# A change to a kernel

A Trainium2 kernel in raw Bass. Each change is traced through the code before it is run; then its result is given, and at the end why.

## The inputs

From the reference program:

~~~python
kernel_name = 'mk_seq_postln_d2_jaxref_r8_927d2f'
~~~

The reference program's inputs, by name, type and shape:

~~~text
L0_attn_x: float32 [4, 512, 256]
L0_attn_wq: float32 [256, 2048]
L0_attn_w_down: float32 [256, 128]
L0_attn_w_up: float32 [128, 4096]
L0_attn_wo: float32 [2048, 256]
L0_ffn_W_router: float32 [256, 8]
L0_ffn_W_gate: float32 [256, 688]
L0_ffn_W_up: float32 [256, 688]
L0_ffn_W_down: float32 [688, 256]
L0_ffn_sA_gate: float32 [256, 8]
L0_ffn_sB_gate: float32 [8, 688]
L0_ffn_sA_up: float32 [256, 8]
L0_ffn_sB_up: float32 [8, 688]
L0_ffn_sA_down: float32 [688, 8]
L0_ffn_sB_down: float32 [8, 256]
L0_ffn_A_gate: float32 [8, 256, 8]
L0_ffn_B_gate: float32 [8, 8, 688]
L0_ffn_A_up: float32 [8, 256, 8]
L0_ffn_B_up: float32 [8, 8, 688]
L0_ffn_A_down: float32 [8, 688, 8]
L0_ffn_B_down: float32 [8, 8, 256]
L0_ffn_expert_bias: float32 [8]
L1_attn_Wq: float32 [256, 2048]
L1_attn_Wk: float32 [256, 2048]
L1_attn_Wv: float32 [256, 2048]
L1_attn_Wo: float32 [2048, 256]
L1_attn_bo: float32 [256]
L1_ffn_gate_w: float32 [64, 256]
L1_ffn_w_gate: float32 [64, 256, 176]
L1_ffn_w_up: float32 [64, 256, 176]
L1_ffn_w_down: float32 [64, 176, 256]
L1_ffn_sw_gate: float32 [256, 352]
L1_ffn_sw_up: float32 [256, 352]
L1_ffn_sw_down: float32 [352, 256]
~~~

## The kernel

This version passes the check below. Parts that the changes do not touch are left out, as marked.

~~~python
from contextlib import ExitStack
import numpy as np
import concourse.bass as bass
from concourse import mybir
ALU = mybir.AluOpType
ACT = mybir.ActivationFunctionType
AX_X = mybir.AxisListType.X
F32 = mybir.dt.float32
F32R = mybir.dt.float32r
BF16 = mybir.dt.bfloat16
U32 = mybir.dt.uint32
P = 128
BATCH, T, D = 4, 512, 256
TOK = BATCH * T
TILES = TOK // P
TPB = T // P
KD = D // P
HEADS, DH = 16, 128
PAIRS = HEADS // 2
STEPS = 2 * BATCH
# ... lines 21 to 40 left out
MASKED = -1.0e30
ROPE_BASE = 10000.0
HALVES = ((0, 0), (0, 1), (1, 0))
def program(nc, io, out):
    ctx = ExitStack()
    with ctx:
        def sem(name):
            return ctx.enter_context(nc.semaphore(name))
        def wait_past(engine, signal, count):
            if not (isinstance(count, int) and count <= 0):
                engine.wait_ge(signal, count)
        ps = ctx.enter_context(nc.psum_tensor("ps", [P, 8, 512], F32))
        BS, BA, BW, BO = 0, 2, 4, 7
# ... lines 54 to 67 left out
        causal = place("causal", 74, [P, T], BF16)
# ... lines 69 to 75 left out
        U_low = place("U_low", 89, [P, HEADS, D], F32R)
        U_high = place("U_high", 174, [P, HEADS, D], F32R)
# ... lines 78 to 80 left out
        nm = place("nm", 153.25, [P, 2, TPB])
# ... lines 82 to 93 left out
        oT_high = place("oT_high", 172, [P, T], F32R)
        oT_low = place("oT_low", 197, [P, T], F32R)
# ... lines 96 to 100 left out
        dn_high = [place(f"dn_high{j}", at, [M0, FT0 // 2, D + NL], F32R) for j, at in enumerate((198.6875, 150))]
# ... lines 102 to 105 left out
        x1T = [[place(f"x1T{i}{h}", at + 4 * h, [P, KD, T], F32R) for h in range(2)] for i, at in enumerate((60, 102))]
# ... lines 107 to 110 left out
        hid_high = [place(f"hid_high{j}", at, [M0, 2, T], F32R) for j, at in enumerate((170, 186, 154))]
# ... lines 112 to 141 left out
        wk3_later = [place(f"wk3_later{h}", at, [P, CHUNKS - 1, KD, CH], F32R) for h, at in enumerate((190, 98))]
        x2T = [[place(f"x2T{b}{h}", at + 4 * h, [P, KD, T], F32R) for h in range(2)] for b, at in enumerate((60, 20, 28, 36))]
# ... lines 144 to 158 left out
        x3T = [[place(f"x3T{i}{h}", a, [P, KD, T], F32R) for h, a in enumerate(at)]
               for i, at in enumerate(((100, 117), (109, 113), (32, 36), (48, 52)))]
        rows = [place(f"rows{i}", at, [P, TPB, ROW]) for i, at in enumerate((61, 56, 104, 40))]
# ... lines 162 to 184 left out
        onehot = [place(f"onehot{h}", at, [P, TOK], F32R) for h, at in enumerate((32, 76))]
# ... lines 186 to 206 left out
        eg = [place(f"eg{i}", at, [P, 4, 2, 2, I1]) for i, at in enumerate(EXPERTS_AT)]
        ed = [place(f"ed{i}", at + 11, [IH, 4, 2, D]) for i, at in enumerate(EXPERTS_AT)]
# ... lines 209 to 221 left out
        olo_ready, olo_first = x_turned, KD * BATCH
# ... lines 223 to 227 left out
        scores_ready, negmax_ready, probs_ready = sem("scores_ready"), sem("negmax_ready"), sem("probs_ready")
        scores_seen = sem("scores_seen")
# ... lines 230 to 233 left out
        out_ready, acc_added, rinv_ready = sem("out_ready"), sem("acc_added"), sem("rinv_ready")
# ... lines 235 to 274 left out
        e_loaded_first = (16, 16, 16, 16, 32, 64)
        rows_stored = [sem("rows_stored"), rope_loaded, la_loaded, dn_loaded]
        rows_stored_first = (0, 16, 16 * 8, 16 * 13)
        dchain = sem("dchain")
        var_ready, rstd_ready = sem("var_ready"), sem("rstd_ready")
        x1_ready, x1_turned, x1hi_ready, x1lo_ready = sem("x1_ready"), sem("x1_turned"), sem("x1hi_ready"), sem("x1lo_ready")
        logits_ready, sig_ready, xa_ready, xa_turned = sem("logits_ready"), sem("sig_ready"), sem("xa_ready"), sem("xa_turned")
        xahi_ready, xalo_ready = sem("xahi_ready"), sem("xalo_ready")
        gate_ready, gated_ready, hid_ready = sem("gate_ready"), sem("gated_ready"), sem("hid_ready")
        down_ready, ha_ready, ha_turned, haT_ready, ffn_ready = (
            sem("down_ready"), sem("ha_ready"), sem("ha_turned"), sem("haT_ready"), sem("ffn_ready"))
        ffn_added = sem("ffn_added")
        hidhi_ready, hidhi_first = pt_copied, 4 * STEPS * PAIRS
        hidlo_ready, hidlo_first = ptlo_ready, 3 * STEPS * PAIRS
        x2_ready, x2hi_ready, x2lo_ready = sem("x2_ready"), sem("x2hi_ready"), sem("x2lo_ready")
        LOOK = 4
        PROJECTIONS = STEPS * PAIRS
        x_dram = io["L0_attn_x"].rearrange("b (i p) d -> b p i d", p=P)
        out_dram = out.rearrange("b (i p) d -> b p i d", p=P)
        wq_dram = io["L0_attn_wq"].rearrange("(k p) n -> p k n", p=P)
        wup_dram = io["L0_attn_w_up"].rearrange("p (h w d) -> p h w d", w=2, d=DH)
        wo_dram = io["L0_attn_wo"].rearrange("(h p) n -> p h n", p=DH)
        def gate_banks(b, m):
            return (5, 6) if m != 1 else (4, 7) if b < 2 else (2, 7)
        def x3_bank(b, k):
            return (1, 5)[k] if b < 2 else k
        def gate_buffer(b, m):
            return gated4[1 if b < 2 and m == 1 else 0]
        def shared_bank(b, h):
            return 7 if h else 4 if b < 2 else 2
        SCATTERED = GROUPS - 2
        last_banks = ((5, 6), (0, 1), (3, 4), (2, 7))
        down_dram = io["L1_ffn_w_down"].rearrange("x (p k) n -> p x (k n)", k=2)
        def wait_rows(engine, b):
            engine.wait_ge(rows_stored[b], rows_stored_first[b] + (48 if b == 0 else 32))
        def wait_gathered(engine, quarters):
            for q in quarters:
                engine.wait_ge(gathered[q], 16 * (GROUPS // 4))
        w0_pieces = [([h[:, k, w, :] for h in gu], gu_in[:, k, w, :]) for k in range(KD) for w in range(2)]
        w0_pieces.insert(2, ([h[:] for h in la], la_in[:]))
        w0_pieces.append(([h[:] for h in lb], lb_in[:]))
        w0_hi_at = {4: (0, 1), 5: (2, 3, 4), 6: (5,)}
        w0_lo_at = {5: (0, 1), 6: (2,), 7: (3, 4, 5)}
        def x1_bank(b):
            return 4 if b else BA
# ... lines 320 to 326 stand in the diff
            for b in range(BATCH):
                sp.dma_start(acc[:, b * TPB:(b + 1) * TPB, :], x_dram[b]).then_inc(x_in[b], 16)
            def load_pair(g):
                wait_past(sp, wq_lo, g)
                sp.dma_start(wq_in[:], wq_dram[:, :, bass.ds(g * (2 * DH), 2 * DH)]).then_inc(wq_loaded, 16)
                wait_past(sp, wk_lo, g)
                sp.dma_start(wk_in[:].rearrange("p (h d) -> p h d", h=2),
                             wup_dram[:, bass.ds(g * 2, 2), 0, :]).then_inc(wk_loaded, 16)
            load_pair(0)
            sp.dma_start(rope[:], io["rope"].rearrange("w p t -> p w t")).then_inc(rope_loaded, 16)
            sp.dma_start(wv[:], wup_dram[:, :, 1, :]).then_inc(wvo_loaded, 16)
            sp.dma_start(wo[:], wo_dram).then_inc(wvo_loaded, 16)
            with sp.Fori(1, PAIRS) as g:
                load_pair(g)
            sp.wait_ge(out_ready, 2 * STEPS * (PAIRS - 2))
            for w, name in enumerate(("gate", "up")):
                sp.dma_start(gu_in[:, :, w, :], io["L0_ffn_W_" + name].rearrange("(k p) n -> p k n", p=P)).then_inc(gu_loaded, 16)
            def load_small():
                for w, name in enumerate(("gate", "up")):
                    sp.dma_start(lb_in[0:R0, w, :], io["L0_ffn_sB_" + name]).then_inc(lb_loaded, 16)
                    sp.dma_start(lb_in[R0:NL, w, :], io["L0_ffn_B_" + name].rearrange("e r n -> (e r) n")).then_inc(lb_loaded, 16)
                sp.dma_start(la_in[:, :, 0:E0], io["L0_ffn_W_router"].rearrange("(k p) n -> p k n", p=P)).then_inc(la_loaded, 16)
                for w, name in enumerate(("gate", "up")):
                    at = E0 + w * NL
                    sp.dma_start(la_in[:, :, at:at + R0], io["L0_ffn_sA_" + name].rearrange("(k p) n -> p k n", p=P)).then_inc(la_loaded, 16)
                    for k in range(KD):
                        sp.dma_start(la_in[:, k, at + R0:at + NL].rearrange("p (e r) -> p e r", r=R0),
                                     io["L0_ffn_A_" + name].rearrange("e (k p) r -> k p e r", p=P)[k]).then_inc(la_loaded, 16)
            for lo, hi, size in ((0, 4, 115), (4, 6, 114)):
                inner = slice(F0S[lo][0], F0S[hi - 1][0] + size)
                sp.dma_start(dn[0:size, lo:hi, 0:D],
                             io["L0_ffn_W_down"][inner, :].rearrange("(i p) n -> p i n", p=size)).then_inc(dn_loaded, 16)
                sp.dma_start(dn[0:size, lo:hi, D:D + R0],
                             io["L0_ffn_sA_down"][inner, :].rearrange("(i p) n -> p i n", p=size)).then_inc(dn_loaded, 16)
                for i in range(lo, hi):
                    sp.dma_start(dn[0:size, i, D + R0:D + NL].rearrange("p (e r) -> p e r", r=R0),
                                 io["L0_ffn_A_down"][:, F0S[i][0]:F0S[i][0] + size, :].rearrange("e p r -> p e r")).then_inc(dn_loaded, 16)
            sp.dma_start(ebias[:], io["L0_ffn_expert_bias"].rearrange("(a e) -> a e", a=1).broadcast_to([P, E0])).then_inc(la_loaded, 16)
            w3 = {n: io["L1_attn_W" + n].rearrange("(k p) n -> p k n", p=P) for n in "qkv"}
            wo3_dram = io["L1_attn_Wo"].rearrange("(j p) n -> p j n", p=P)
            sp.wait_ge(roped, 4 * STEPS * PAIRS)
            load_small()
            sp.dma_start(bo_sb[:], io["L1_attn_bo"].rearrange("(a e) -> a e", a=1).broadcast_to([P, D])).then_inc(dn_loaded, 16)
            sp.wait_ge(acc_added, 4 * STEPS * PAIRS)
            sp.dma_start(ldn[0:R0, :], io["L0_ffn_sB_down"]).then_inc(dn_loaded, 16)
            sp.dma_start(ldn[R0:NL, :], io["L0_ffn_B_down"].rearrange("e r n -> (e r) n")).then_inc(dn_loaded, 16)
            def load_chunk(c):
                cols = bass.ds(c * CH, CH)
# ... lines 375 to 380 left out
                sp.dma_start(wo3_in[:], wo3_dram[:, bass.ds(c * PPC, PPC), :]).then_inc(wo3_loaded, 16)
                wait_past(sp, wk3_ready, c)
                sp.dma_start(wk3_in[:], w3["k"][:, :, cols]).then_inc(wk3_loaded, 16)
            def load_key_sums(n, half):
                sp.wait_ge(ks_stored, 16 * n + 16)
                if not (isinstance(n, int) and n < 2):
# ... lines 387 to 401 left out
            for w, name in enumerate(("gate", "up")):
# ... lines 403 to 407 left out
            def load_hidden(s):
                i = s % RING
                for w, name in enumerate(("gate", "up")):
# ... lines 411 to 451 left out
        def _(pool):
            nc.gpsimd.memset(ident[:], 0.0).then_inc(zeroed, 1)
            nc.gpsimd.memset(causal[:], 0.0).then_inc(zeroed, 1)
# ... lines 455 to 461 left out
            nc.gpsimd.affine_select(out=causal[:, T - P:T], in_=causal[:, T - P:T], compare_op=ALU.is_ge, fill=MASKED, base=0,
                                    pattern=[[-1, P]], channel_multiplier=1).then_inc(consts_ready, 1)
            def rotate(dst, b, idx, parity, scores_before):
                pool.wait_ge(products_ready, 2 * idx + 2)
                if scores_before is not None:
                    pool.wait_ge(scores_ready, scores_before)
                byc, bys = prod[parity]
                for h in range(2):
# ... lines 470 to 472 left out
                    nc.gpsimd.tensor_tensor(dst[64:128, h, b, :], bys[r, 0, :], byc[r, 1, :],
                                            ALU.add).then_inc(roped, 1)
# ... lines 475 to 477 left out
            def u_rest(j, turned):
                pool.wait_ge(roped, 4 * turned)
                pool.wait_ge(uhi_ready, uhi_first + j + 1)
                nc.gpsimd.tensor_tensor(U_low[:, 2 * j:2 * j + 2, :], U[:, 2 * j:2 * j + 2, :],
                                        U_high[:, 2 * j:2 * j + 2, :].bitcast(F32), ALU.subtract).then_inc(ulo_ready, 1)
# ... lines 483 to 487 left out
            def pair(g, first, last):
                for n in range(STEPS - LOOK if last else STEPS):
                    b = (n + LOOK) // 2 % BATCH
                    if last and n == 2:
                        pool.wait_ge(roped, 4 * (g * STEPS + LOOK + n))
                        root(1)
                        pool.wait_ge(rstd_ready, 1)
                    before = g * (4 * STEPS) + 4 * (2 * (n // 2) - 2)
                    if first and n < STEPS - LOOK:
                        before = None
                    rotate((qT, kT)[n % 2], b, g * STEPS + (LOOK + n), n % 2, before)
# ... lines 499 to 516 left out
            pool.wait_ge(acc_added, 4 * STEPS * PAIRS)
# ... lines 518 to 533 left out
            def halve_wk3(c, between=None):
                pool.wait_ge(wk3_loaded, 16 * c + 16)
                if isinstance(c, int) and c == 0:
                    o = [w[:] for w in wk3_first]
                else:
                    o = [w[:, bass.ds(c - 1, 1), :, :].rearrange("p c k n -> p (c k) n") for w in wk3_later]
# ... lines 540 to 638 left out
            for s in range(GROUPS):
                nc.gpsimd.indirect_dma_start(out=xg[:, s, :], out_offset=None, in_=rows_dram,
                                             in_offset=bass.IndirectOffsetOnAxis(ap=gidx[:, s:s + 1], axis=0)).then_inc(gathered[s // 4], 16)
            pool.wait_ge(sidx_ready, 1)
            for s in range(SCATTERED):
# ... lines 644 to 650 left out
                nc.gpsimd.indirect_dma_start(out=sums_dram, out_offset=bass.IndirectOffsetOnAxis(ap=sidx[:, s:s + 1], axis=0),
                                             in_=xg[:, s, 0:D], in_offset=None, compute_op=ALU.add).then_inc(scattered, 16)
# ... lines 653 to 655 left out
        def _(act):
            def copy(o, i):
                return nc.scalar.activation(o, i, ACT.Copy)
            def split_wq(g):
                act.wait_ge(wq_loaded, 16 * g + 16)
                nc.scalar.activation(wq[0][:], wq_in[:], ACT.Copy, scale=SCALE).then_inc(wq_hi, 1)
# ... lines 662 to 671 left out
            def u_high(j):
                act.wait_ge(u_copied, 8 + j)
                copy(U_high[:, 2 * j:2 * j + 2, :], U[:, 2 * j:2 * j + 2, :]).then_inc(uhi_ready, 1)
# ... lines 675 to 714 left out
            def step(g, n, first, last):
                s = g * STEPS + n
                start = first and n == 0
                hh = n % 2
                def exps(i):
                    act.wait_ge(negmax_ready, 4 * s + i + 1)
# ... lines 721 to 723 left out
                    nc.scalar.activation(probs[hh][:, off:off + (i + 1) * P], ps[:, BS + i % 2, 0:(i + 1) * P], ACT.Exp,
                                         bias=nm[:, hh, i:i + 1], scale=-1.0,
                                         accum_out=rs[:, hh, i:i + 1]).then_inc(probs_ready, 1)
                exps(0)
                exps(1)
                if not start:
                    act.wait_ge(pv_done, s)
                    copy(oT_high[:], ps[:, BO, :]).then_inc(ot_copied, 1)
# ... lines 732 to 742 left out
                copy(pT[:, 0, 0:2 * P], ps[:, BW + 2, 0:2 * P])
                copy(pT[:, 1, P:2 * P], ps[:, BW + 2, 2 * P:3 * P]).then_inc(pt_copied, 1)
                act.wait_ge(transposed, 3 * s + 2)
                copy(pT[:, :, 2 * P:3 * P], ps[:, BW, 0:3 * P].rearrange("p (k q) -> p k q", q=P)).then_inc(pt_copied, 1)
                act.wait_ge(transposed, 3 * s + 3)
                copy(pT[:, :, 3 * P:4 * P], ps[:, BW + 1, 0:3 * P].rearrange("p (k q) -> p k q", q=P)).then_inc(pt_copied, 1)
                copy(pT_end[:], ps[:, BW + 1, 3 * P:4 * P]).then_inc(pt_copied, 1)
# ... lines 750 to 755 left out
            def pair(g, first, last):
                for n in range(STEPS):
# ... lines 758 to 778 left out
            def x2_rows(b):
                act.wait_ge(x2_ready, b * TPB + TPB)
                t = bass.ds(b * TPB, TPB)
                copy(x2[0][:, t, 0:D - 1], acc[:, t, 0:D - 1]).then_inc(x2hi_ready, 1)
            def dn_halves(j):
                act.wait_ge(dn_loaded, 13 * 16)
                if j:
                    act.wait_ge(acc_added, 4 * STEPS * PAIRS)
# ... lines 787 to 791 left out
            def ffn0(b, last):
                for m, (f, size) in enumerate(F0S):
# ... lines 794 to 816 left out
            act.wait_ge(pv_done, STEPS * PAIRS)
            copy(oT_high[:], ps[:, BO, :]).then_inc(ot_copied, 1)
# ... lines 819 to 823 left out
            def keys(n, p, bank=1):
                act.wait_ge(k_ready, 4 * n + (p + 1))
                if p == 0 and not (isinstance(n, int) and n == 0):
                    act.wait_ge(g_ready, 2 * n)
                relu(k3[0][:, p, :], ps[:, bank, :]).then_inc(khi_ready, 1)
            def grams(n, half):
                for k in (1, 0):
                    act.wait_ge(g_ready, 2 * n + (2 - k))
                    if k == 1 and not (isinstance(n, int) and n == 0):
# ... lines 833 to 838 left out
            def turned(u):
                act.wait_ge(qt_ready, u + 1)
                if not (isinstance(u, int) and u == 0):
# ... lines 842 to 900 left out
            def exps4(b):
                act.wait_ge(nmx4_ready, b + 1)
                for i in range(TPB):
                    nc.scalar.activation(e4[:, i, :], ps[:, 2, i * E1:(i + 1) * E1], ACT.Exp, bias=nmx4[:, i:i + 1],
                                         accum_out=sm4[:, i:i + 1]).then_inc(exp4, 1)
# ... lines 906 to 953 left out
            def outputs4(s):
# ... lines 955 to 963 left out
                nc.scalar.activation(y_in[s % 2][:], ps[:, 3, 0:D], ACT.Copy, scale=wslot[:, s:s + 1]).then_inc(y_scaled, 1)
# ... lines 965 to 985 left out
            for b in range(BATCH - 1):
                act.wait_ge(shift_ready, b + 1)
                for t in range(b * TPB, b * TPB + TPB):
                    nc.scalar.activation(fin[:, t, :], fin[:, t, :], ACT.Identity, bias=shift16[:, t:t + 1],
                                         scale=rstd16[:, t:t + 1]).then_inc(out_done, 1)
        @block.vector
        def _(dve):
# ... lines 993 to 1001 left out
            def o_rest(s):
                dve.wait_ge(ot_copied, s + 1)
                rest(oT_low[:], ps[:, BO, :], oT_high[:]).then_inc(olo_ready, 1)
            def products(idx, parity, early, between=None):
# ... lines 1006 to 1008 left out
                for w in range(2):
                    if w and between is not None:
# ... lines 1011 to 1014 left out
                for k in range(KD):
                    dve.wait_ge(xhi_ready, 2 * b + k + 1)
                    rest(xT[1][:, k, b * T:(b + 1) * T], ps[:, 2 * b + k, :],
                         xT[0][:, k, b * T:(b + 1) * T]).then_inc(xlo_ready, 1)
            def c_rests(b):
                dve.wait_ge(chi_ready, b + 1)
                rest(cT[1][:, b * T:(b + 1) * T], ps[:, b, :], cT[0][:, b * T:(b + 1) * T]).then_inc(clo_ready, 1)
            x_rests(0)
            dve.wait_ge(wd_hi, 1)
            rest(wd[1][:], wd_in[:], wd[0][:]).then_inc(wd_lo, 1)
            x_rests(1)
            x_rests(2)
            c_rests(0)
            x_rests(3)
            for b in range(1, BATCH):
                c_rests(b)
            split_wq(0)
            split_wk(0)
            for b in range(BATCH):
                dve.wait_ge(ctok_ready, b + 1)
                rest(c_tok[1][:, b, :, :], ps[:, 4 + b, 0:(TPB - 1) * P].rearrange("p (i l) -> p i l", i=TPB - 1),
                     c_tok[0][:, b, :, :]).then_inc(clo_ready, 1)
            dve.wait_ge(rope_loaded, 16)
            dve.wait_ge(consts_ready, 5)
            for idx in range(LOOK - 1):
                products(idx, idx % 2, idx < 2)
            done = [0, 0]
            def link(ins):
                done[1] += 1
                return ins.then_inc(dchain, 1)
            def settle():
                dve.wait_ge(dchain, done[0] + done[1])
            def settle_by_memset():
                settle()
                nc.vector.memset(scratch[:], 0.0)
            def tiles(b):
                return [acc[:, bass.ds(b * TPB + i, 1), :] for i in range(TPB)]
            def statistics(tiles, n):
                nc.vector.memset(scratch[:], 0.0)
                for i, a in enumerate(tiles):
                    link(nc.vector.bn_stats(stat[:, i, :], a))
                settle_by_memset()
                for i in range(len(tiles)):
                    link(nc.vector.bn_aggr(meanvar[:, i, :], stat[:, i, :]))
                settle()
# ... lines 1060 to 1082 stand in the diff
                nc.vector.reciprocal(rinv[:, hh, :], rs[:, hh, :]).then_inc(rinv_ready, 1)
                dve.wait_ge(pt_copied, 4 * s + 1)
                rest(pT_low[:, 0, 0:2 * P], ps[:, BW + 2, 0:2 * P], pT[:, 0, 0:2 * P])
                rest(pT_low[:, 1, P:2 * P], ps[:, BW + 2, 2 * P:3 * P], pT[:, 1, P:2 * P]).then_inc(ptlo_ready, 1)
                for i in (2, 3):
# ... lines 1088 to 1093 stand in the diff
                    split_wk(g + 1)
                if last:
                    if n == 2:
                        dve.wait_ge(acc_added, 4 * s)
                        statistics(tiles(0), None)
                    if n == 3:
                        dve.wait_ge(rstd_ready, 1)
                        for i, a in enumerate(tiles(0)):
                            nc.vector.tensor_scalar(a, a, meanvar[:, i, 0:1], rstd[:, i:i + 1],
                                                    ALU.subtract, ALU.mult).then_inc(x1_ready, 1)
                    if n == 6:
                        x1_rests(0)
                    if n in w0_lo_at:
                        for m in w0_lo_at[n]:
                            halves, whole = w0_pieces[m]
                            dve.wait_ge(w0_hi, w0_first + m + 1)
                            rest(halves[1], whole, halves[0]).then_inc(w0_lo, 1)
            def x1_rests(b):
                for k in range(KD):
                    dve.wait_ge(x1hi_ready, b * KD + (k + 1))
                    rest(x1T[b % 2][1][:, k, :], ps[:, x1_bank(b) + k, :], x1T[b % 2][0][:, k, :]).then_inc(x1lo_ready, 1)
# ... lines 1115 to 1131 stand in the diff
            pair(PAIRS - 1, False, True)
            def norm1(b):
                statistics(tiles(b), 2 * b)
                dve.wait_ge(x1_turned, 2 * b)
                for i, a in enumerate(tiles(b)):
                    nc.vector.tensor_scalar(x1s[:, i, :], a, meanvar[:, i, 0:1], rstd[:, i:i + 1],
                                            ALU.subtract, ALU.mult).then_inc(x1_ready, 1)
                for i, a in enumerate(tiles(b)):
                    link(nc.vector.tensor_scalar(a, a, meanvar[:, i, 0:1], rstd[:, i:i + 1], ALU.subtract, ALU.mult))
            def route0(b):
                bank = logits_bank(b)
                dve.wait_ge(sig_ready, b + 1)
                link(nc.vector.tensor_tensor(biased[:], sig[:], ebias[:].rearrange("p (a e) -> p a e", a=1).broadcast_to([P, TPB, E0]),
                                             ALU.add))
                settle_by_memset()
                for i in range(TPB):
                    link(nc.vector.max(top8[:, i, :], biased[:, i, :]))
                settle_by_memset()
                for i in range(TPB):
                    link(nc.vector.max_index(topi[:, i, :], top8[:, i, :], biased[:, i, :]))
                settle()
                link(nc.vector.tensor_copy(topf[:], topi[:]))
                settle()
                for n, o in enumerate((one0, one1)):
                    link(nc.vector.tensor_tensor(o[:], iota8[:, 0:E0].rearrange("p (a e) -> p a e", a=1).broadcast_to([P, TPB, E0]),
                                                 topf[:, :, n:n + 1].broadcast_to([P, TPB, E0]), ALU.is_equal))
                settle()
                link(nc.vector.tensor_tensor(one0[:], one0[:], one1[:], ALU.add))
                settle()
                link(nc.vector.tensor_tensor(picked[:], one0[:], sig[:], ALU.mult))
                settle()
                link(nc.vector.tensor_reduce(den[:], picked[:], AX_X, ALU.add))
                settle()
                link(nc.vector.tensor_scalar(den[:], den[:], 1e-8, float(R0), ALU.add, ALU.mult))
                settle()
                link(nc.vector.reciprocal(den[:], den[:]))
                settle()
                link(nc.vector.tensor_tensor(wnext[:, :, 1:1 + E0], picked[:],
                                             den[:].rearrange("p (i a) -> p i a", a=1).broadcast_to([P, TPB, E0]), ALU.mult))
                settle()
                for i in range(TPB):
                    w = wnext[:, i:i + 1, :].rearrange("p a (e r) -> p a e r", r=1).broadcast_to([P, 2, 1 + E0, R0])
                    nc.vector.tensor_tensor(
                        xa[:, i, :].rearrange("p (w e r) -> p w e r", w=2, r=R0),
                        ps[:, bank + i // 2, (i % 2) * NA + E0:(i % 2 + 1) * NA].rearrange("p (w e r) -> p w e r", w=2, r=R0),
# ... lines 1177 to 1187 left out
            def norm2(b):
                for i, a in enumerate(tiles(b)):
                    nc.vector.tensor_scalar(a, a, meanvar[:, i, 0:1], rstd[:, i:i + 1],
                                            ALU.subtract, ALU.mult).then_inc(x2_ready, 1)
            def add_bias(b):
                dve.wait_ge(x2lo_ready, b + 1)
                r = acc[:, b * TPB:(b + 1) * TPB, :]
                return nc.vector.tensor_tensor(r, r, bo_sb[:].rearrange("p (a n) -> p a n", a=1).broadcast_to([P, TPB, D]), ALU.add)
# ... lines 1196 to 1206 left out
            def ffn0(b, last):
                for m, (f, size) in enumerate(F0S):
                    dve.wait_ge(gated_ready, b * FT0 + (m + 1))
                    if m == 0 and not (isinstance(b, int) and b == 0):
# ... lines 1211 to 1245 left out
                for i, a in enumerate(tiles(b)):
                    dve.wait_ge(ffn_ready, b * TPB + (i + 1))
                    nc.vector.tensor_tensor(a, a, ps[:, i:i + 1, 0:D], ALU.add).then_inc(ffn_added, 1)
# ... lines 1249 to 1256 left out
            o_rest(STEPS * PAIRS - 1)
            add(STEPS * PAIRS - 1, STEPS - 1)
            xa_rests(0)
            dve.wait_ge(acc_added, 4 * STEPS * PAIRS)
# ... lines 1261 to 1271 left out
            def add3(u, tile):
                a = acc[:, tile, :]
                dve.wait_ge(out3_ready, u + 1)
                nc.vector.tensor_tensor(a, a, ps[:, 6 + tile % 2, 0:D], ALU.add).then_inc(added3, 1)
            def statistics16(b, source, between=None):
                for t in range(b * TPB, b * TPB + TPB):
                    if between is not None and t == b * TPB + TPB // 2:
# ... lines 1279 to 1285 left out
                nc.vector.tensor_scalar(vareps16[:, at], meanvar16[:, at, 1], EPS, None, ALU.add).then_inc(var_ready, 1)
# ... lines 1287 to 1300 left out
            def chunk3(c, first, last):
                for b in range(BATCH):
                    n = c * BATCH + b
                    for i in range(TPB):
# ... lines 1305 to 1334 left out
                        nc.vector.tensor_reduce(nrm[:], qk[:].rearrange("p (h e) -> p h e", e=64), AX_X, ALU.add).then_inc(norm_ready, 1)
# ... lines 1336 to 1414 left out
            def take_slots():
                dve.wait_ge(slots_turned, 1)
                nc.vector.tensor_scalar(idxf[:], ps[:, 3, 2 * P:2 * P + GROUPS], -1.0, float(TOK), ALU.mult, ALU.add).then_inc(idx_ready, 1)
# ... lines 1418 to 1462 left out
            def scatter_rows():
# ... lines 1464 to 1466 left out
                for o in range(2):
                    link(nc.vector.tensor_scalar(spare[:, o:GROUPS:2], idxf[:, o:GROUPS:2], -1.0, lane[:, o:o + 1], ALU.mult, ALU.add))
# ... lines 1469 to 1471 left out
                nc.vector.tensor_tensor(sidx[:], spare[:], idxf[:], ALU.add).then_inc(sidx_ready, 1)
            def weigh(q):
# ... lines 1474 to 1479 left out
                nc.vector.tensor_reduce(wslot[:, 4 * q:4 * q + 4], wtmp[:, 4 * q:4 * q + 4, :], AX_X, ALU.add).then_inc(wslot_ready, 1)
# ... lines 1481 to 1504 left out
            for s in range(GROUPS):
# ... lines 1506 to 1516 left out
                if s == 12:
                    dve.wait_ge(consts4, 10)
                    dve.wait_ge(down4, 2 * BATCH)
                    link(nc.vector.tensor_scalar(spare[:, 0:2], idxf[:, SCATTERED:GROUPS], float(-(TOK // 2)), None, ALU.add))
                if s in (12, 13):
                    h = s - 12
                    settle()
                    for half, index in enumerate((idxf[:, s + 2:s + 3], spare[:, h:h + 1])):
                        nc.vector.tensor_scalar(onehot[h][:, half * (TOK // 2):(half + 1) * (TOK // 2)], tokens[:], index, None,
                                                ALU.is_equal).then_inc(onehot_ready, 1)
            def add_sums(b):
                dve.wait_ge(sums_loaded[b], sums_loaded_first[b] + 16)
                dve.wait_ge(y_summed, SCATTERED // 2 + b + 1)
                for j, bank in enumerate(last_banks[b]):
                    t = b * TPB + 2 * j
                    link(nc.vector.tensor_tensor(fin[:, t:t + 2, :], fin[:, t:t + 2, :],
                                                 ps[:, bank, :].rearrange("p (i n) -> p i n", i=2), ALU.add))
                settle()
            def first_sums():
                dve.wait_ge(y_summed, SCATTERED // 2 + 1)
                for j, bank in enumerate(last_banks[0]):
                    t = 2 * j
                    link(nc.vector.tensor_tensor(acc[:, t:t + 2, :], acc[:, t:t + 2, :],
                                                 ps[:, bank, :].rearrange("p (i n) -> p i n", i=2), ALU.add))
                settle()
            def add_first_sums():
                dve.wait_ge(sums_loaded[0], sums_loaded_first[0] + 16)
                link(nc.vector.tensor_tensor(fin[:, 0:TPB, :], fin[:, 0:TPB, :], acc[:, 0:TPB, :], ALU.add))
# ... lines 1545 to 1564 left out
        def _(pe):
            def mm3(o, lhs, rhs, start, stop):
                for j, (a, c) in enumerate(HALVES):
# ... lines 1568 to 1598 left out
                    t0 = b * T + i * P
                    for h in range(2):
                        last = pe.matmul(ps[:, 4 + b, i * P:(i + 1) * P], cT[h][:, t0:t0 + P], identr[:],
                                         start=h == 0, stop=h == 1)
                last.then_inc(c_turned, 1)
            def project(which, b, idx, g):
                if not (isinstance(idx, int) and idx == 0):
                    pe.wait_ge(products_ready, 2 * idx)
                pe.wait_ge(wq_lo if which == 0 else wk_lo, g + 1)
                t = slice(b * T, (b + 1) * T)
                for half in range(2):
                    o = ps[:, BA + half, :]
                    if which == 0:
                        for k in range(KD):
                            last = mm3(o, lambda a: wq[a][:, k, half:2 * DH:2], lambda c: xT[c][:, k, t], k == 0, k == KD - 1)
                    else:
                        last = mm3(o, lambda a: wk[a][:, half:2 * DH:2], lambda c: cT[c][:, t], True, True)
                last.then_inc(proj_ready, 1)
            def turn_wv():
                pe.wait_ge(wvo_loaded, 32)
                for j in range(4):
                    if j == 2:
                        pe.wait_ge(ctok_ready, 4)
                        pe.wait_ge(clo_ready, BATCH + 4)
                    for i in range(4):
                        last = pe.transpose(ps[:, (0, 1, 4, 5)[j], i * P:(i + 1) * P], wv[:, 4 * j + i, :], ident[:])
                    last.then_inc(wv_turned, 1)
            def multiply_wv_wo(j):
                pe.wait_ge(wvT_ready, max(j // 2 + 1, (1, 1, 1, 2, 3, 4, 1, 1)[j]))
                if j >= 6:
                    pe.wait_ge(u_copied, j - 5)
                for i in range(2):
                    last = pe.matmul(ps[:, (6, 7, 0, 1, 4, 5, 6, 7)[j], i * D:(i + 1) * D], wvT[:, 2 * j + i, :],
                                     wo[:, 2 * j + i, :], start=True, stop=True)
                last.then_inc(u_ready, 1)
            project(0, 0, 0, 0)
            turn_wv()
            multiply_wv_wo(0)
            for idx in range(1, LOOK):
                project(idx % 2, idx // 2, idx, 0)
                for j in range(3 * idx - 2, min(3 * idx + 1, 8)):
                    multiply_wv_wo(j)
            pe.wait_ge(u_copied, 4)
            def pv_and(s, n):
# ... lines 1643 to 1649 stand in the diff
                                  start=k == 0 and h == 0, stop=False)
                pe.wait_ge(pt_copied, 4 * s + 4)
                pe.matmul(ps[:, BO, 3 * P:T], c_end[:, b, :], pT_end[:], start=False, stop=False)
                pe.wait_ge(ptlo_ready, 3 * s + 3)
                for k in range(TPB - 1):
                    last = pe.matmul(ps[:, BO, k * P:T], c_tok[0][:, b, k, :], pT_low[:, k, k * P:T],
                                     start=False, stop=k == TPB - 2)
# ... lines 1657 to 1674 stand in the diff
                    pe.wait_ge(xalo_ready, b * 2)
                rows_in = x1s if b else acc
                for k in range(KD):
                    for i in range(TPB):
                        last = pe.transpose(ps[:, x1_bank(b) + k, i * P:(i + 1) * P], rows_in[:, i, k * P:(k + 1) * P], ident[:])
                    last.then_inc(x1_turned, 1)
            def step(g, n, first, last_pair):
                s = g * STEPS + n
                b, hh = n // 2, n % 2
                before = (s - 1, g if n else g - 1, (n - 1) % STEPS)
                def scores(i):
                    if not (first and n == 0 and i < 2):
                        pe.wait_ge(probs_ready, 4 * s + i - 1)
                    bank = BS + i % 2
                    pe.matmul(ps[:, bank, 0:(i + 1) * P], qT[:, hh, b, i * P:(i + 1) * P], kT[:, hh, b, 0:(i + 1) * P],
                              start=True, stop=True).then_inc(scores_ready, 1)
                pe.wait_ge(roped, g * (4 * STEPS) + 4 * (2 * b + 2))
                scores(0)
                scores(1)
                if not (first and n == 0):
                    pv_and(before[0], before[2])
                scores(2)
                scores(3)
                if first and n == 1:
                    pe.wait_ge(ulo_ready, ulo_first + 1)
                if not (first and n == 0):
                    project_out(*before)
                if n + LOOK < STEPS or not last_pair:
                    project((n + LOOK) % 2, (n + LOOK) // 2 % BATCH, s + LOOK, g if n + LOOK < STEPS else g + 1)
                if n == 6 and last_pair:
                    pe.wait_ge(products_ready, 2 * PROJECTIONS)
                    turn_x1(0)
                for i in range(TPB):
                    pe.wait_ge(probs_ready, 4 * s + i + 1)
                    if first and n == 0 and i == 0:
                        pe.wait_ge(u_copied, 8)
# ... lines 1711 to 1718 stand in the diff
                        off = P * (i * (i + 1) // 2 + k)
                        last = pe.transpose(ps[:, bank, at * P:(at + 1) * P], probs[hh][:, off:off + P], ident[:])
                    if i:
                        last.then_inc(transposed, 1)
            def pair(g, first, last):
                for n in range(STEPS):
                    step(g, n, first, last)
            pair(0, True, False)
            pe.wait_ge(ulo_ready, ulo_first + HEADS // 2)
            with pe.Fori(1, PAIRS - 1) as g:
                pair(g, False, False)
            pair(PAIRS - 1, False, True)
            def first_products(b):
                pe.wait_ge(x1lo_ready, b * KD + KD)
                if b:
                    pe.wait_ge(xa_ready, b * TPB)
                for i in range(TPB):
                    for k in range(KD):
                        last = mm3(ps[:, logits_bank(b) + i // 2, (i % 2) * NA:(i % 2 + 1) * NA],
                                   lambda a: x1T[b % 2][a][:, k, i * P:(i + 1) * P], lambda c: la[c][:, k, :], k == 0, k == KD - 1)
                last.then_inc(logits_ready, 1)
            def turn_xa(b):
                pe.wait_ge(xa_ready, b * TPB + TPB)
                pe.wait_ge(x1lo_ready, b * KD + KD)
                for w in range(2):
                    for i in range(TPB):
                        last = pe.transpose(ps[0:NL, xa_bank(b) + w, i * P:(i + 1) * P], xa[:, i, w * NL:(w + 1) * NL], ident[:])
                    last.then_inc(xa_turned, 1)
            def turn_x2(b, bank):
                pe.wait_ge(x2_ready, b * TPB + TPB)
                for k in range(KD):
                    for i in range(TPB):
                        last = pe.transpose(ps[:, bank + k, i * P:(i + 1) * P],
                                            acc[:, b * TPB + i, k * P:(k + 1) * P], ident[:])
                    last.then_inc(x2_turned, 1)
            def base_products(b, m, w):
                f, size = F0S[m]
                for k in range(KD):
                    mm3(ps[0:size, 2 * w + m % 2, :], lambda a: gu[a][:, k, w, f:f + size],
                        lambda c: x1T[b % 2][c][:, k, :], k == 0, False)
            def ffn0(b, first, last_one):
                def base(m, w):
                    base_products(b, m, w)
                def lora(m, w):
# ... lines 1763 to 1794 left out
                for i in range(TPB):
# ... lines 1796 to 1799 left out
                    for m, (f, size) in enumerate(F0S):
# ... lines 1801 to 1805 left out
                    for m, (f, size) in enumerate(F0S):
# ... lines 1807 to 1816 left out
                for i in range(TPB):
                    pe.matmul(ps[:, i, 0:D], haT[:, i * P:(i + 1) * P], ldn[:], start=False, stop=True,
                              skip_group_check=True).then_inc(ffn_ready, 1)
            pe.wait_ge(w0_lo, w0_first + 3)
            first_products(0)
            pv_and(STEPS * PAIRS - 1, STEPS - 1)
            pe.wait_ge(w0_lo, w0_first + 5)
            base_products(0, 0, 1)
            project_out(STEPS * PAIRS - 1, PAIRS - 1, STEPS - 1)
# ... lines 1826 to 1830 left out
            def queries(u, b, i):
                if not (isinstance(u, int) and u == 0):
# ... lines 1833 to 1837 left out
            def keys(n, c, b, p, bank=1):
                if not (isinstance(n, int) and n == 0):
                    pe.wait_ge(klo_ready, 4 * n + p)
                t = slice(p * P, p * P + P)
                at_first = isinstance(c, int) and c == 0
                for k in range(KD):
                    last = mm3(ps[:, bank, :], lambda a: x2T[b][a][:, k, t],
                               lambda h: wk3_first[h][:, k, :] if at_first else wk3_later[h][:, bass.ds(c - 1, 1), k, :],
                               k == 0, k == KD - 1)
                last.then_inc(k_ready, 1)
            def grams(n, b):
                pe.wait_ge(klo_ready, 4 * n + 4)
                for k in (1, 0):
                    if not (isinstance(n, int) and n == 0):
# ... lines 1852 to 1859 left out
            def key_values(n):
                pe.wait_ge(g_copied, 2 * n + 2)
                for p in range(PPC):
                    for k in (1, 0):
                        for h in range(2):
                            j = slice(p * P + 64 * h, p * P + 64 * h + 64)
                            last = pe.matmul(ps[64 * h:64 * h + 64, 2, j], wv3[:, k, j], g3[:, k, j],
                                             start=k == 1, stop=k == 0, skip_group_check=True)
                last.then_inc(kv_ready, 1)
            def turn(u):
                pe.wait_ge(qs_ready, u + 1)
                if not (isinstance(u, int) and u == 0):
# ... lines 1872 to 1883 left out
            def outputs(u, n, i):
# ... lines 1885 to 1887 left out
                if not (isinstance(u, int) and u < 2):
# ... lines 1889 to 1991 left out
            def turn_slots():
                pe.wait_ge(kept_ready, 1)
                pe.wait_ge(consts4, 3)
                for x in range(4):
                    last = pe.matmul(ps[32 * x:32 * x + 32, 3, 2 * P:2 * P + GROUPS], kept[:], lanes[:, x, :], start=True, stop=True,
                                     skip_group_check=True)
                last.then_inc(slots_turned, 1)
            def down4_products(b, h):
                if h == 0:
                    pe.wait_ge(hid4_ready, b * FT1 + FT1)
                for j in range(2):
                    i = 2 * h + j
                    for m, (f, size) in enumerate(F1T):
# ... lines 2005 to 2050 left out
            def gate_up(s):
# ... lines 2052 to 2054 left out
                for k in range(KD):
                    for x in range(4):
                        r = slice(32 * x, 32 * x + 32)
                        last = pe.matmul(ps[r, 1, 0:2 * I1], xsT[s % 2][:, k, r], eg[s % RING][:, x, :, k, :],
                                         start=k == 0, stop=k == KD - 1, skip_group_check=True)
# ... lines 2060 to 2066 left out
            def down(s):
# ... lines 2068 to 2070 left out
                for k in range(2):
                    for x in range(4):
                        r = slice(32 * x, 32 * x + 32)
                        last = pe.matmul(ps[r, 3, 0:D], hET[:, k, r], ed[s % RING][:, x, k, :],
                                         start=k == 0, stop=k == 1, skip_group_check=True)
# ... lines 2076 to 2097 left out
            def shared_of_second(j):
# ... lines 2099 to 2102 left out
                pe.matmul(ps[:, last_banks[1][j], :], ident[:], acc[:, t:t + 2, :].rearrange("p i n -> p (i n)"),
                          start=True, stop=True, skip_group_check=True)
# ... lines 2105 to 2124 left out
            def last_rows(b):
# ... lines 2126 to 2132 left out
                for i in range(TPB):
# ... lines 2134 to 2137 left out
                    for h in range(2):
                        for j, part in enumerate((y_in[h], y_rest[h])):
                            last = pe.matmul(o, onehot[h][:, t * P:(t + 1) * P], part[:], start=b == 0 and h == j == 0,
                                             stop=h == j == 1, skip_group_check=b == 1)
# ... lines 2142 to 2173 left out
~~~

## The check

Each version is built for the chip and then run in the instruction-level simulator with its race detector on. The run must end, and the outputs must be finite and agree with the reference within bounds. A version can fail by a data race, a semaphore race, a deadlock, NaN or inf, wrong values, a read of memory that it has not written, or a refusal by the build. The simulator fills memory that was never written with NaN and refuses most reads of bytes that still belong to an earlier tile. The race detector takes semaphore waits and drains, with what follows from them, as order. Queue order serves between TensorE's matmuls and transposes, except in the row-tile case below; on another engine it does not order a compute instruction's write after an earlier compute instruction's read, whatever the distance. It also counts as data races, when nothing orders them, two engines on one PSUM bank and 32-partition quadrant, reads included; two matmuls from different row tiles of one tiling mode into one bank and quadrant; and two Pool instructions in which different Q7 cores both read or both write the same 16 partitions, the cores being counted from each operand's start partition. A wait on an engine's compute instruction covers its earlier compute instructions. Most reads of SBUF or PSUM bytes last written under another tensor's name are refused, padding included.

## Change 1, to the kernel above

~~~diff
--- before.py
+++ after.py
@@ -320,7 +320,10 @@
         def logits_bank(b):
             return 6 if b else 0
         def xa_bank(b):
-            return 4 if b else 6
+            return 4 if b else 5
+        OUT_TILES = (2, 3, 0, 1)
+        def out_bank(i):
+            return BW if i >= 2 else BO
         block = ctx.enter_context(nc.Block())
         @block.sync
         def _(sp):
@@ -1060,23 +1063,22 @@
                 nc.vector.tensor_scalar(vareps[:], meanvar[:, :, 1], EPS, None, ALU.add).then_inc(var_ready, 1)
                 if n is not None:
                     dve.wait_ge(rstd_ready, n)
+            def top(s, hh, i):
+                dve.wait_ge(scores_ready, 4 * s + i + 1)
+                dve.sem_inc(scores_seen, 1)
+                row = ps[:, BS + i % 2, 0:(i + 1) * P]
+                nc.vector.tensor_tensor_reduce(out=row, in0=row, in1=causal[:, T - (i + 1) * P:T], scale=-1.0, scalar=-MASKED,
+                                               op0=ALU.add, op1=ALU.min, accum_out=nm[:, hh, i:i + 1]).then_inc(negmax_ready, 1)
             def step(g, n, first, last):
                 s = g * STEPS + n
                 hh = n % 2
-                def top(i):
-                    dve.wait_ge(scores_ready, 4 * s + i + 1)
-                    dve.sem_inc(scores_seen, 1)
-                    row = ps[:, BS + i % 2, 0:(i + 1) * P]
-                    nc.vector.tensor_tensor_reduce(out=row, in0=row, in1=causal[:, T - (i + 1) * P:T], scale=-1.0, scalar=-MASKED,
-                                                   op0=ALU.add, op1=ALU.min, accum_out=nm[:, hh, i:i + 1]).then_inc(negmax_ready, 1)
-                top(0)
-                top(1)
+                following = not (last and n == STEPS - 1)
                 if n <= STEPS - LOOK or not last:
                     products(s + (LOOK - 1), (n + 1) % 2, False, None if first and n == 0 else s - 1)
                 else:
                     o_rest(s - 1)
-                top(2)
-                top(3)
+                top(s, hh, 2)
+                top(s, hh, 3)
                 if not (first and n == 0):
                     add(s - 1, (n - 1) % STEPS)
                 dve.wait_ge(probs_ready, 4 * s + 4)
@@ -1088,6 +1090,8 @@
                     dve.wait_ge(pt_copied, 4 * s + 2 * i - 2)
                     q = slice(i * P, (i + 1) * P)
                     rest(pT_low[:, :, q], ps[:, BW + i - 2, 0:3 * P].rearrange("p (k q) -> p k q", q=P), pT[:, :, q]).then_inc(ptlo_ready, 1)
+                    if following:
+                        top(s + 1, 1 - hh, i - 2)
                 if n == 3 and not last:
                     split_wq(g + 1)
                 if n == 4 and not last:
@@ -1115,17 +1119,19 @@
             def add(s, n):
                 b, hh = n // 2, n % 2
                 dve.wait_ge(rinv_ready, s + 1)
-                for i in range(TPB):
-                    dve.wait_ge(out_ready, 2 * s + i // 2 + 1)
-                    if i == 0 and (not isinstance(s, int) or s > 0):
+                for j, i in enumerate(OUT_TILES):
+                    dve.wait_ge(out_ready, 2 * s + j // 2 + 1)
+                    if j == 0 and (not isinstance(s, int) or s > 0):
                         dve.wait_ge(acc_added, 4 * s)
                     a = acc[:, b * TPB + i, :]
-                    nc.vector.scalar_tensor_tensor(out=a, in0=ps[:, BW + i // 2, (i % 2) * D:(i % 2 + 1) * D],
+                    nc.vector.scalar_tensor_tensor(out=a, in0=ps[:, out_bank(i), (i % 2) * D:(i % 2 + 1) * D],
                                                    scalar=rinv[:, hh, i:i + 1], in1=a,
                                                    op0=ALU.mult, op1=ALU.add).then_inc(acc_added, 1)
             def pair(g, first, last):
                 for n in range(STEPS):
                     step(g, n, first, last)
+            top(0, 0, 0)
+            top(0, 0, 1)
             pair(0, True, False)
             with dve.Fori(1, PAIRS - 1) as g:
                 pair(g, False, False)
@@ -1643,7 +1649,7 @@
                 b = n // 2
                 pe.wait_ge(pt_copied, 4 * s + 3)
                 if not isinstance(s, int) or s > 0:
-                    pe.wait_ge(olo_ready, olo_first + s)
+                    pe.wait_ge(acc_added, 4 * s)
                 for k in range(TPB - 1):
                     for h in range(2):
                         pe.matmul(ps[:, BO, k * P:T], c_tok[h][:, b, k, :], pT[:, k, k * P:T],
@@ -1657,18 +1663,17 @@
                 last.then_inc(pv_done, 1)
             def project_out(s, g, n):
                 pe.wait_ge(ot_copied, s + 1)
-                for i in range(TPB):
-                    for part in (U_high, U_low):
-                        pe.matmul(ps[:, BW + i // 2, (i % 2) * D:(i % 2 + 1) * D], oT_high[:, i * P:(i + 1) * P],
-                                  part[:, bass.ds(2 * g + n % 2, 1), :], start=i % 2 == 0 and part is U_high, stop=False,
-                                  skip_group_check=True)
-                pe.wait_ge(olo_ready, olo_first + s + 1)
-                for i in range(TPB):
-                    last = pe.matmul(ps[:, BW + i // 2, (i % 2) * D:(i % 2 + 1) * D], oT_low[:, i * P:(i + 1) * P],
-                                     U_high[:, bass.ds(2 * g + n % 2, 1), :], start=False, stop=True,
-                                     skip_group_check=True)
-                    if i % 2:
-                        last.then_inc(out_ready, 1)
+                head = bass.ds(2 * g + n % 2, 1)
+                for j in range(2):
+                    for i in OUT_TILES[2 * j:2 * j + 2]:
+                        o, t = ps[:, out_bank(i), (i % 2) * D:(i % 2 + 1) * D], oT_high[:, i * P:(i + 1) * P]
+                        pe.matmul(o, t, U_high[:, head, :], start=i % 2 == 0, stop=False, skip_group_check=True)
+                        pe.matmul(o, t, U_low[:, head, :], start=False, stop=False, skip_group_check=True)
+                    pe.wait_ge(olo_ready, olo_first + s + 1)
+                    for i in OUT_TILES[2 * j:2 * j + 2]:
+                        last = pe.matmul(ps[:, out_bank(i), (i % 2) * D:(i % 2 + 1) * D], oT_low[:, i * P:(i + 1) * P],
+                                         U_high[:, head, :], start=False, stop=True, skip_group_check=True)
+                    last.then_inc(out_ready, 1)
             def turn_x1(b):
                 pe.wait_ge(x1_ready, b * TPB + TPB)
                 if b:
@@ -1711,8 +1716,8 @@
                     if not (first and n == 0):
                         if i == 0:
                             pe.wait_ge(ptlo_ready, 3 * s - 2)
-                        if i >= 2:
-                            pe.wait_ge(acc_added, 4 * s - 4 + 2 * (i - 1))
+                        if i == 2:
+                            pe.wait_ge(acc_added, 4 * s - 2)
                     bank = BW + (2, 2, 0, 1)[i]
                     for k in range(i + 1):
                         at = k if i != 1 else k + 1
~~~

### Trace

1. The hunks in order.
 - `xa_bank(0)` goes from 6 to 5. `OUT_TILES = (2, 3, 0, 1)` and `out_bank` (tiles 2,3 in bank 4, tiles 0,1 in bank 7) are new.
 - DVE: `top` takes `s, hh, i`. Row blocks 0 and 1 of step s+1 are now handled inside step s, one after each of the last two `rest` calls.
 - `add` walks `OUT_TILES` and reads `out_bank`. Two tops are issued before `pair(0, ...)`.
 - PE `pv_and`: the wait becomes `acc_added, 4 * s`.
 - PE `project_out`: two passes of two tiles.
 - PE transposes: only i == 2 waits, on `acc_added, 4 * s - 2`.

2. Bank map: scores 0,1; projections 2,3; transposes go to `BW + (2, 2, 0, 1)[i]`, that is 6, 6, 4, 5; PV result 7. The outputs move from 4,5 to 4,7.

3. Does `project_out(s)` overwrite the PV result in bank 7 while it is being read? Pass j=0 writes bank 4 only, then `pe.wait_ge(olo_ready, olo_first + s + 1)`. That count comes from `o_rest(s)`, the DVE read of bank 7. The ACT read ends at `ot_copied` s+1, which is waited on at the top. Pass j=1 follows both, so its first write to bank 7 is ordered.

4. Accumulation flags: i=2 and i=0 carry `start=True`. By the Trainium skill's PSUM page, such a matmul clears the whole bank's bits in the written quadrants. Tiles 3 and 1 then find columns 256..511 clear and overwrite, and the U_low and oT_low products add. No start falls in the middle of a pair: in each bank the even tile's start comes first. The PV group of bank 7 has already been evacuated. The sums are complete.

5. Bank 4 before pass j=0 of s: it held transposes i=2 of s. `pv_and(s)` waits `pt_copied, 4 * s + 4` and `ptlo_ready, 3 * s + 3`, so both readers are finished. At s=0 these are 4 and 3, both reachable.

6. `out_ready` gains 2 per s: 2s+1 after tiles 2,3 and 2s+2 after tiles 0,1. `add` waits `2 * s + j // 2 + 1`: j=0,1 gives 2s+1 with tiles 2,3, and j=2,3 gives 2s+2 with tiles 0,1. The counts match the permuted order.

7. Transposes of step s: i=2 writes bank 4, which `add(s-1)` reads for its first two tiles. Its increments run 4s-3, 4s-2, 4s-1, 4s, so 4s-2 covers exactly those. For s=1 the value is 2. i=3 writes bank 5 with its wait removed. Who still reads bank 5? Only the copies and `rest` of step s-1, and `pv_and(s-1)`, earlier on PE, waited for `pt_copied` 4s and `ptlo_ready` 3s. Closed.

8. PV(s) now writes bank 7 after outputs of s-1. `acc_added` 4s means all four tiles of `add(s-1)` were read. The removed wait on olo_ready s is implied, since `add(s-1)` needed `out_ready`, which followed that olo wait. For s=0 there is no wait, and bank 7 was only a U product; the passing order leaves that path unchanged. In the loop the condition `not isinstance(s, int)` takes the wait.

9. Could that wait deadlock? PE step s calls `pv_and(s-1)` and needs `add(s-2)`, which DVE does in step s-1 after top(s-1, 3). That needs scores 2,3 of s-1 and `project_out(s-2)`, both in PE step s-1. For s=2: `acc_added` 4 from `add(0)` in DVE step 1, fed by PE step 1. No circle.

10. Early tops: within DVE step s, `top(s+1, ., 0)` waits `scores_ready` 4s+5. PE reaches it after the transposes of s, `probs_ready` 4s+3, and `roped` for its b. Even s+1 needs rotations through idx s+2; odd needs s+1. DVE step s already issued `products(s+3)`, so both are available. For step 0 the prelude issued idx 0..2 and idx 0,1 are required. At n=7 the next pair needs idx 8g+9; DVE has issued 8g+10.

11. Does DVE still owe PE something behind these tops? The following `rest` for i=3, `split_wq`, `split_wk` and the statistics are wanted later. ptlo 3s+3 is wanted by `pv_and(s)` after scores 0,1 of s+1. `split_wq(g+1)` in step 3 comes behind top(4), and PE wants it only at step 4's `project`, after scores 0,1. `split_wk` at 4 serves the project at 5 likewise. No wait is inverted.

12. Last pair: statistics at n=2 come behind top(3), which needs roped through idx 8g+3. Pool holds only idx 8g+6 onward behind `rstd_ready`. `turn_x1(0)` at PE n=6 needs `x1_ready` from DVE n=3. At n=7 `following` is False, so no top(64) is awaited. Each step still has four tops, in the same overall order, and `scores_seen` keeps its count.

13. Buffer reuse by early tops: `nm[:, 1 - hh, 0]` was last read by exps of s-1. DVE has waited `probs_ready` 4s+4 in this step, which covers them. Bank 0 is written in place: PE scored there after probs 4s+3, and top waits on that score. Exps of s+1 write `rs[:, 1 - hh]`, read by the reciprocal of s-1, earlier on DVE than the increment ACT awaits. The `probs` half has its transposes of s-1 earlier on PE than those scores. Ordered.

14. oT_high rewritten for s+1: ACT waits `pv_done` s+2, and PV(s+1) follows `project_out(s)` on PE. oT_low follows `ot_copied`. Both WARs close.

15. Tail: PV(63) waits `acc_added` 252, given by `add(62)` in DVE step 7. `project_out(63)` uses banks 4 and 7. The xa turn of b=0 moves to 5,6, off the bank that `add(63)` reads. Its exact call is in left-out lines, after the printed `project_out`. Banks 5,6 were last read under `ptlo_ready` 192, already waited. `turn_x1(1)` into 4,5 waits `xalo_ready` 2, and DVE issues `xa_rests(0)` after `add(63)`. `first_products(1)` in 6,7 comes later on PE. The left-out ACT and DVE reads presumably call `xa_bank`; nothing printed contradicts it.

16. `scalar_tensor_tensor` keeps one PSUM input, so by the Trainium skill's PSUM page that operand is legal. No SBUF is added.

17. Weighing: every moved access met a wait. The riskiest is pass j=1 of `project_out` into bank 7, closed by the olo_ready wait before it, with the next PV closed by `acc_added, 4 * s`. The forecast is a pass, with some residue for the unseen tail.

Verdict before the run: it passes the check (chance of passing: 85 in 100).

### Result

The version passed the check. It also gave the right result on a Trainium2 chip.

## Why change 1 passed

A near version failed with a data race:

~~~text
PsumBankConflict: PSUM bank conflict (core 0): DVE READ(ps) and the earlier PE WRITE(ps) both use PSUM bank 7, partitions 0-31, and nothing orders them: the earlier instruction is PE instruction #3064 and engine DVE is only synchronized with PE instructions through #3050.
Prior Instruction I-8580 :  PE Matmult out=[dt.float32@ps_set+3968:[[4096, 72], [1, 128]]] in=[dt.float32@ident_set:[[128, 128], [1, 128]], dt.float32@xa_set+504:[[576, 128], [1, 72]]] start_tensor_calc=True stop_tensor_calc=True is_transpose=True tile_size=(128, 128) tile_position=(0, 0)  update:S[xa_turned]++1
[cut]
~~~

From that version to this one:

~~~diff
--- before.py
+++ after.py
@@ -321,5 +321,5 @@
             return 6 if b else 0
         def xa_bank(b):
-            return 4 if b else 6
+            return 4 if b else 5
         OUT_TILES = (2, 3, 0, 1)
         def out_bank(i):
~~~

The delicate place is the seam after the last step. `out_bank` now puts output tiles 0 and 1 in `BO`, bank 7, so `add(STEPS * PAIRS - 1, STEPS - 1)` reads banks 4 and 7 on DVE. After `project_out(STEPS * PAIRS - 1, ...)`, PE may go on to turn xa of batch 0 without waiting for that add: `turn_xa` prints waits on `xa_ready` and `x1lo_ready` only. With `return 4 if b else 5` it writes banks 5 and 6, which the add does not touch.

The near version had `return 4 if b else 6`. Its message names a transpose into `ps_set+3968`. Since 3968 = 7*512 + 3*128, that is bank 7, i = 3. The source `xa_set+504` = 3*144 + 72 gives w = 1, with 72 output partitions. The unordered DVE read of bank 7 is likely the add of tiles 0 and 1; the message names no line for it. The rule, from the check and the message, is that two engines on one bank and quadrant must be ordered.

Within the steps, pass j=1 of `project_out` starts bank 7 after `pe.wait_ge(olo_ready, olo_first + s + 1)`. The next PV waits `acc_added, 4 * s`, which covers all four reads of the preceding add.

The trace in hindsight. The forecast was right. Step 15 decides it: xa of batch 0 moves "off the bank that `add(63)` reads", the fault that the near run shows. Steps 3 and 8 close bank 7 inside the loop. The counts in step 15 hold on recount: 4 * 63 = 252 and 3 * 63 + 3 = 192.



Step 15 rested on left-out lines: the call of `turn_xa(0)`, the later place of `first_products(1)`, and the guess that unseen ACT and DVE reads "presumably call `xa_bank`". The pass removes the doubt about this tail for the checked run. The chip's right result was reported separately.

To carry over. When an output moves to another PSUM bank, follow its last read past the loop and check every later PE write to that bank, here the first turn of the next phase, for a wait on that read or a different bank.
